# A change to a kernel

A Trainium2 kernel in raw Bass. Each change is traced through the code before it is run; then its result is given, and at the end why.

## The inputs

From the reference program:

~~~python
kernel_name = 'mk_gnn_preln_d4_gnn_r8_bb3ce4'
~~~

The reference program's inputs, by name, type and shape:

~~~text
x: float32 [6250, 64]
src: int32 [206250]
dst: int32 [206250]
edge_type_8: int32 [206250]
edge_weight: float32 [206250]
L0_gnn_W: float32 [64, 64]
L0_gnn_att_src: float32 [4, 16]
L0_gnn_att_dst: float32 [4, 16]
L0_gnn_bias: float32 [64]
L0_gnn_gamma: float32 [64]
L0_gnn_beta: float32 [64]
L1_gnn_weight: float32 [64, 64]
L1_gnn_bias: float32 [64]
L2_gnn_W: float32 [64, 64]
L2_gnn_b: float32 [64]
L3_gnn_basis1: float32 [4, 64, 64]
L3_gnn_comp1: float32 [8, 4]
L3_gnn_root1: float32 [64, 64]
L3_gnn_bias1: float32 [64]
L3_gnn_basis2: float32 [4, 64, 64]
L3_gnn_comp2: float32 [8, 4]
L3_gnn_root2: float32 [64, 64]
L3_gnn_bias2: float32 [64]
~~~

## The kernel

This version passes the check below. Parts that the changes do not touch are left out, as marked.

~~~python
import concourse.bass as bass
from concourse import mybir
from contextlib import ExitStack
NODES = 6250
EDGES = 206250
DIM = 64
HEADS = 4
CH = DIM // HEADS
RELS = 8
BASES = 4
SLOPE = 0.2
EPS = 1e-5
P = 128
WINDOWS = -(-NODES // P)
# ... lines 15 to 17 left out
LASTW = WINDOWS - 1
# ... lines 19 to 31 left out
CPW = WINDOWS + 1
COLV = WINDOWS + 2
GS = (10, 8, 8, 8, 8, 8)
G0 = (0, 10, 18, 26, 34, 42)
NG = len(GS)
assert sum(GS) == CPW
# ... lines 38 to 48 left out
def is_zero(dx):
    return isinstance(dx, int) and dx == 0
def gnn_stack(nc, x, src, dst, etype, eweight, w0, att_src, att_dst, bias0, gamma0, beta0, w1t, b1, w2t, b2,
              basis1, comp1, root1, bias1, basis2, comp2, root2, bias2, out):
    f32, i32, bf16 = mybir.dt.float32, mybir.dt.int32, mybir.dt.bfloat16
    ALU, ACT, AX = mybir.AluOpType, mybir.ActivationFunctionType, mybir.AxisListType
# ... lines 55 to 60 stand in the diff
        def sb(name, shape, dt=f32):
            return ctx.enter_context(nc.sbuf_tensor(name, shape, dt))
        def sem(name):
            return ctx.enter_context(nc.semaphore(name))
# ... lines 65 to 78 left out
        csA = sb("csA", [P, WINDOWS * CPW], bf16)
        cdtA = sb("cdtA", [P, WINDOWS * CPW], bf16)
        cdA = sb("cdA", [P, WINDOWS * CPW], bf16)
        ewB = sb("ewB", [P, WINDOWS * CPW])
        csA3, cdtA3, cdA3 = (v[:, :].rearrange("p (w c) -> p w c", w=WINDOWS) for v in (csA, cdtA, cdA))
        typS = Y[:, :, :].rearrange("p w c -> p (w c)")[:, 0:WINDOWS * CPW // 2].bitcast(bf16)
# ... lines 85 to 100 left out
        pidx = sb("pidx", [P, 6])
# ... lines 102 to 121 left out
        arena = sb("arena", [P, ARENA // 4])
# ... lines 123 to 125 left out
        class Carve:
            def __init__(self, at=0):
                self.at = at
            def take(self, n, dt=f32):
                size = n * (2 if dt is bf16 else 4)
                size = -(-size // 32) * 32
                a = self.at
                self.at += size
                assert self.at <= ARENA, self.at
                v = arena[:, a // 4:(a + size) // 4]
                if dt is not f32:
                    v = v.bitcast(dt)
                return v[:, 0:n]
# ... lines 139 to 151 left out
        cv = Carve()
# ... lines 153 to 155 left out
        rec_at = cv.at
        rec = cv.take(ECOLS * REC, bf16)
        rec3 = rec.rearrange("p (j f) -> p j f", f=REC)
        raw_at = cv.at
        E = cv.take(NJ * (EW + 3), bf16).rearrange("p (j c) -> p j c", j=NJ)
        cv.at = max(cv.at, raw_at + 3 * 6464)
        small_at = cv.at
# ... lines 163 to 165 left out
        keym, rank, rk, w2c, isd, gd, t37, r2, colv, slot, oe, oscan, zero37, u37 = (cv.take(NJ) for _ in range(14))
# ... lines 167 to 171 left out
        cdS = cv.take(3 * CPW, bf16).rearrange("p (t c) -> p t c", t=3)
        cb = cv.take(CPW, bf16)
        tcode = cv.take(2 * P, bf16)
        rc = Carve(raw_at)
        srcI, dstI, typI = (rc.take(COLS, i32) for _ in range(3))
# ... lines 177 to 183 left out
        fs, fe, fz = (rc.take(4 * WINDOWS)[0:32].rearrange("p (t w) -> p t w", t=4) for _ in range(3))
        f1, f2, f3, f4 = (rc.take(WINDOWS)[0:32] for _ in range(4))
        cnt_junk = rc.take(WINDOWS * CPW, bf16)
        cv = Carve()
        BC = [cv.take(2 * GS[0] * P, bf16) for _ in range(3)]
        OT = [cv.take(2 * GS[0] * P, bf16) for _ in range(3)]
        OD = [cv.take(GS[0] * P, bf16).rearrange("p (k n) -> p k n", n=P) for _ in range(3)]
        W3W = PARTS * (DIM + HEADS)
        W3 = [cv.take(GS[0] * W3W, bf16).rearrange("p (k c) -> p k c", c=W3W) for _ in range(2)]
        WV = DIM + HEADS
        Wf = [cv.take(GS[0] * WV).rearrange("p (k c) -> p k c", c=WV) for _ in range(2)]
        Rf = [cv.take(GS[0] * WV).rearrange("p (k c) -> p k c", c=WV) for _ in range(2)]
        mx = [cv.take(GS[0] * HEADS).rearrange("p (k c) -> p k c", c=HEADS) for _ in range(2)]
        cdw = cv.take(CPW)
# ... lines 198 to 203 left out
        cv = Carve()
        CD = [cv.take(GS[0] * P, bf16).rearrange("p (k n) -> p k n", n=P) for _ in range(3)]
        CS = [cv.take(GS[0] * P, bf16).rearrange("p (k n) -> p k n", n=P) for _ in range(3)]
        AB = [cv.take(GS[0] * P, bf16) for _ in range(3)]
        ccs, ccd = cv.take(CPW), cv.take(CPW)
        c_OM = cv.take(MC * P, bf16).rearrange("p (m n) -> p m n", m=MC)
        c_part = cv.take(WIDE)
        c_Gm = cv.take(MC * DIM).rearrange("p (m c) -> p m c", m=MC)
        c_Rm = cv.take(MC * DIM).rearrange("p (m c) -> p m c", m=MC)
# ... lines 213 to 219 stand in the diff
        RG = [cv.take(GS[0] * RW, bf16).rearrange("p (k c) -> p k c", c=RW) for _ in range(2)]
        r_cdw = cv.take(CPW)
        r_OM = cv.take(MC * 2 * P, bf16).rearrange("p (m n) -> p m n", m=MC)
        r_Gm = cv.take(MC * DIM).rearrange("p (m c) -> p m c", m=MC)
# ... lines 224 to 229 left out
        cv = Carve(2 * HTN)
        qsrc, qdst, qtyp, qew, qrel = (cv.take(COLS) for _ in range(5))
# ... lines 232 to 240 left out
        late_at = cv.at
# ... lines 242 to 248 left out
        qI = [rc.take(COLS, i32) for _ in range(2)]
        s_load, s_edges, s_x, s_xtail = sem("s_load"), sem("s_edges"), sem("s_x"), sem("s_xtail")
        s_dstrow = sem("s_dstrow")
        s_wts, s_wts3, s_wr = sem("s_wts"), sem("s_wts3"), sem("s_wr")
        s_const, s_pool, s_dve = sem("s_const"), sem("s_pool"), sem("s_dve")
        s_var, s_std, s_centered, s_squared = sem("s_var"), sem("s_std"), sem("s_centered"), sem("s_squared")
        s_h, s_h1, s_hrest, s_h2, s_hparts = sem("s_h"), sem("s_h1"), sem("s_hrest"), sem("s_h2"), sem("s_hparts")
        s_w, s_hT, s_hTc, s_y, s_yc = sem("s_w"), sem("s_hT"), sem("s_hTc"), sem("s_y"), sem("s_yc")
        s_stat, s_statT, s_statD, s_statA, s_runs = (sem(n) for n in (
            "s_stat", "s_statT", "s_statD", "s_statA", "s_runs"))
        s_c0, s_c0T, s_keys = sem("s_c0"), sem("s_c0T"), sem("s_keys")
        s_self, s_pself, s_t0, s_th = sem("s_self"), sem("s_pself"), sem("s_t0"), sem("s_th")
        s_held, s_table, s_begin, s_out = sem("s_held"), sem("s_table"), sem("s_begin"), sem("s_out")
        k_step, k_cum, k_pref, k_rank, k_free = (sem(n) for n in ("k_step", "k_cum", "k_pref", "k_rank", "k_free"))
        k_pool, k_ov, k_ovp, k_oe, k_slot = (sem(n) for n in ("k_pool", "k_ov", "k_ovp", "k_oe", "k_slot"))
        k_exp, k_perm, k_code, k_ew, k_cd = (sem(n) for n in ("k_exp", "k_perm", "k_code", "k_ew", "k_cd"))
# ... lines 265 to 277 stand in the diff
        q_gath = [[sem(f"q{n}_gath{s}") for s in range(STOP)] for n in range(6)]
        q_zp, q_zt, q_zc, q_zo = sem("q_zp"), sem("q_zt"), sem("q_zc"), sem("q_zo")
        KINDS = ("attention", "count", "weight", "relation", "relation")
        NN = WINDOWS * NG
# ... lines 282 to 290 left out
        def _(sp):
            sp.dma_start(X[:, 0:LASTW, :],
                         x[0:LASTW * P, :].rearrange("(w p) c -> p w c", p=P)).then_inc(s_x, 16)
            sp.wait_ge(s_xtail, 1)
            sp.dma_start(X[0:TAIL, LASTW, :], x[LASTW * P:NODES, :]).then_inc(s_x, 16)
            sp.dma_start(dstB_i, dst[0:1, :].to_broadcast((P, COLS))).then_inc(s_dstrow, 16)
            sp.dma_start(dstI, dst).then_inc(s_edges, 16)
            sp.dma_start(srcI, src).then_inc(s_edges, 16)
            sp.dma_start(typI, etype).then_inc(s_edges, 16)
            sp.dma_start(ewraw, eweight).then_inc(s_edges, 16)
            for n, v in enumerate((bias0, gamma0, beta0, b1, b2, bias1, bias2)):
                sp.dma_start(rows[:, n, :], v.rearrange("(a c) -> a c", a=1).to_broadcast((P, DIM))).then_inc(s_wts3, 16)
            for n, (b, c, rt) in enumerate(((basis1, comp1, root1), (basis2, comp2, root2))):
                for half in (slice(0, DIM), slice(DIM, P)):
                    sp.dma_start(basis[half, n, :, :], b.rearrange("b i o -> i b o")).then_inc(s_wts3, 16)
                    sp.dma_start(Wr[half, n, RELS, :], rt).then_inc(s_wts3, 16)
                sp.dma_start(comp[:, n, :, :].rearrange("p r b -> p (r b)"),
                             c.rearrange("r b -> (r b)").rearrange("(a c) -> a c", a=1)
                             .to_broadcast((P, RELS * BASES))).then_inc(s_wts3, 16)
            with sp.Fori(0, WINDOWS) as d:
                sp.wait_ge(k_tcode, d + 2)
                sp.dma_start(codes[bass.ds(d, 1)].rearrange("o t c n -> c (o t) n"),
                             tcode[0:CPW, :].rearrange("c (t n) -> c t n", t=2)).then_inc(k_tdma, 16)
            sp.wait_ge(s_t0, 1)
            sp.dma_start(t0.rearrange("(w p) c -> p w c", p=P), Y[:, :, :]).then_inc(s_table, 16)
            sp.wait_ge(s_runs, 1)
            runs = sp.value_load(runs_i[0:1, 0:1], min_val=1, max_val=2)
            sp.wait_ge(k_tdma, 16 * (WINDOWS + 1))
            with sp.If(runs > 1):
                for to, of in ((qrel.bitcast(i32), src), (qI[0], dst), (qI[1], etype), (qew, eweight)):
# ... lines 321 to 347 stand in the diff
            sp.dma_start(out[LASTW * P:NODES, :], X[0:TAIL, LASTW, :]).then_inc(s_load, 16)
            sp.wait_ge(s_load, 32)
            sp.wait_ge(s_table, 16 * 6)
        @block.gpsimd
        def _(pool):
# ... lines 353 to 365 left out
            made = 0
            for n in range(2):
                for b in range(BASES):
                    of_base = basis[:, n, b, :][:, None, :].to_broadcast((P, RELS, DIM))
                    of_relation = comp[:, n, :, b][:, :, None].to_broadcast((P, RELS, DIM))
# ... lines 371 to 373 left out
                    made += 1
                    pool.wait_ge(s_wr, made)
                    if b > 0:
                        pool.tensor_tensor(total, total, term, ALU.add).then_inc(s_wr, 1)
                        made += 1
                        pool.wait_ge(s_wr, made)
            PA, PC = 24, 3
            at = [None, 0]
            def plink(ins, hold=False):
                at[1] += 1
                ins.then_inc(k_pool, 1)
                pool.wait_ge(k_pool, at[0] + at[1])
                if hold:
                    pool.sem_inc(s_held, 1)
            def places(dx, first):
                at[0], at[1] = (0 if first else dx * (PA + PC) - PC), 0
                c = pool.value_load(c0i[0:1, bass.ds(dx, 1)], min_val=0, max_val=COLS - 1)
                plink(pool.tensor_tensor(w2c, w2[:, bass.ds(c, NJ)], pbase[:, 0:1].to_broadcast((P, NJ)), ALU.add))
                plink(pool.tensor_copy(tgc, tg32[:, bass.ds(c, NJ)]), True)
                plink(pool.tensor_scalar(isd, w2c, pbase[:, 1:2], None, ALU.is_equal))
# ... lines 394 to 420 left out
                plink(pool.tensor_scalar(u37, colv, -1.0, float(CPW), ALU.mult, ALU.add))
# ... lines 422 to 424 left out
                assert at[1] == PA
            def untyped_codes(dx, base):
                at[0], at[1] = base, 0
# ... lines 428 to 433 left out
                assert at[1] == PC
            pool.wait_ge(s_keys, 1)
            places(0, True)
            with pool.Fori(1, WINDOWS) as d:
# ... lines 438 to 442 left out
            def gather_all(n, table, width, by, tables, both=False):
                pool.wait_ge(s_table, 16 * tables)
                with pool.Fori(0, WINDOWS) as w:
                    with pool.Fori(0, COLS // STOP) as i:
                        for s in range(STOP):
# ... lines 448 to 452 left out
                            if both:
# ... lines 454 to 468 left out
            def split_few(of, rest, to, v, hi, mid, lo):
                mlink(pool.tensor_copy(to[:, :, hi:hi + v], of))
                mlink(pool.tensor_tensor(rest, of, to[:, :, hi:hi + v], ALU.subtract))
# ... lines 472 to 474 left out
            def lowest(order, dx, g, v):
                n = dx * NG + g
                sz = GS[g]
                pool.wait_ge(f_mid, order * NN + n + 1)
                pool.tensor_tensor(W3[g % 2][:, 0:sz, 2 * v:3 * v], Rf[g % 2][:, 0:sz, 0:v],
                                   W3[g % 2][:, 0:sz, v:2 * v], ALU.subtract).then_inc(f_low, 1)
            def few_bc(a, n):
                return a[:, :, None].to_broadcast((P, MC, n))
            pool.wait_ge(s_table, 16 * 2)
            pool.wait_ge(s_begin, 1)
            with pool.If(runs > 1):
                gather_all(1, t0, WIDE, 0, 2, True)
            with pool.Else():
# ... lines 488 to 490 left out
                for g in range(NG):
# ... lines 492 to 496 left out
                    if g == 4:
                        pool.wait_ge(f_mexp, 1)
                        for h in range(HEADS):
                            mlink(pool.tensor_tensor(
                                Wm[:, :, h * CH:(h + 1) * CH], Gm[:, :, h * CH:(h + 1) * CH],
                                Wm[:, :, DIM + h:DIM + h + 1].to_broadcast((P, MC, CH)), ALU.mult))
                        split_few(Wm, Gm[:, :, 0:WV], W3m, WV, 0, WV, 2 * WV)
                with pool.Fori(1, WINDOWS) as d:
# ... lines 505 to 507 left out
            pool.wait_ge(s_begin, 2)
# ... lines 509 to 516 left out
            pool.wait_ge(s_begin, 3)
# ... lines 518 to 531 left out
            for n in (3, 4):
                pool.wait_ge(s_table, 16 * (n + 2))
                pool.wait_ge(s_begin, n + 1)
# ... lines 535 to 545 left out
        def _(act):
            for n, v in enumerate((att_src, att_dst)):
                act.dma_start(att[:, n, :], v.rearrange("h c -> (h c)").rearrange("(a c) -> a c", a=1)
                              .to_broadcast((P, DIM))).then_inc(s_wts, 16)
# ... lines 550 to 600 left out
            def evict_turned(dx):
                act.wait_ge(k_tr, dx + 2)
                act.wait_ge(k_tdma, dx * 16 + 16)
                act.activation(tcode[0:CPW, :], psb[5][0:CPW, 0:2 * P], ACT.Copy).then_inc(k_tcode, 1)
# ... lines 605 to 624 left out
            def highest(order, dx, g, v):
                n = dx * NG + g
                act.wait_ge(f_whole, 2 * order * NN + n + 3)
                act.wait_ge(f_scat, 2 * order * NN + n + 2)
                act.activation(W3[g % 2][:, 0:GS[g], 0:v], Wf[g % 2][:, 0:GS[g], 0:v], ACT.Copy).then_inc(f_high, 1)
            def middle(order, dx, g, v):
                n = dx * NG + g
                act.wait_ge(f_rest, order * NN + n + 1)
# ... lines 633 to 638 left out
            act.wait_ge(s_begin, 1)
# ... lines 640 to 664 left out
            act.wait_ge(s_begin, 2)
            with act.If(runs < 2):
                with act.Fori(0, WINDOWS) as d:
                    for g in range(NG):
                        n = d * NG + g
                        act.wait_ge(f_gath, n + NN + 4)
                        act.wait_ge(f_scat, n + NN + 1)
# ... lines 672 to 679 left out
            act.wait_ge(s_begin, 3)
# ... lines 681 to 689 left out
            for n in (3, 4):
                o = n - 3
                act.wait_ge(s_begin, n + 1)
                with act.If(runs < 2):
                    def gathered(dx, g):
                        for i in range(GS[g] // 2):
                            q = G0[g] // 2 + i
                            act.wait_ge(r_gath, dx * (CPW // 2) + (o * WINDOWS * (CPW // 2) + q + 1))
                            if i == 0:
                                act.wait_ge(r_scat, dx * NG + (o * NN + g + 1))
                            act.activation(RG[g % 2][:, 2 * i:2 * i + 2, :].rearrange("p k c -> p (k c)"),
                                           ps[q % 2][:, 0:2 * RW], ACT.Copy).then_inc(r_ev, 1)
# ... lines 702 to 713 left out
                    def relate(dx, first, last):
                        for g in range(NG):
                            if g < NG - 1:
                                gathered(dx, g + 1)
                            elif not last:
                                gathered(dx + 1, 0)
                            if not first:
# ... lines 721 to 731 left out
                    with act.Fori(1, LASTW) as d:
# ... lines 733 to 741 left out
        def _(pe):
            def turn(n):
                width = (WIDE, DIM, DIM)[n]
                hT = hT_first if n == 0 else hT_later
                def flips(c):
                    v = n * CHUNKS + c
                    pe.wait_ge(s_hparts, 4 * n + (1 if c < 4 else 2))
# ... lines 749 to 780 left out
            def prefix(dx, j, first):
                pe.wait_ge(k_cum, dx * NJ + j + 1)
                here, i = ring_before(j, 4)
                if here or not first:
# ... lines 785 to 792 left out
            def permute(dx, j):
                pe.wait_ge(k_exp, dx * NJ + j + 1 + NJ)
                if j == 0 and not is_zero(dx):
# ... lines 796 to 802 left out
            def turn_codes(dx):
# ... lines 804 to 806 left out
                pe.transpose(psb[5][0:CPW, 0:P], cdS[:, 0, :], identb[:, :])
                pe.transpose(psb[5][0:CPW, P:2 * P], cdS[:, 2, :], identb[:, :]).then_inc(k_tr, 1)
            def sort_body(dx, first, last):
                for t in range(NJ + LAG):
# ... lines 811 to 816 left out
                    if t == 22 and not first:
# ... lines 818 to 821 left out
            with pe.Fori(1, LASTW) as d:
# ... lines 823 to 843 left out
            def add_all(n, v):
                with pe.Fori(0, WINDOWS) as w:
                    with pe.Fori(0, COLS) as i:
# ... lines 847 to 866 left out
            with pe.If(runs > 1):
                with pe.Fori(0, WINDOWS) as w:
                    with pe.Fori(0, COLS) as i:
# ... lines 870 to 872 left out
                                  start=False, stop=True).then_inc(q_mm, 1)
            pe.sem_inc(f_gath, 3)
            pe.sem_inc(f_scat, 3)
            def gather(order, dx, g, attends):
# ... lines 877 to 883 stand in the diff
                    to = bank_at(g, k)
                    for a in range(PARTS):
                        if c < WINDOWS:
                            rhs = Hp[:, c, a * v:(a + 1) * v]
                        else:
                            rhs = Hp[:, bass.ds(dx, 1), a * v:(a + 1) * v].rearrange("p w c -> p (w c)")
                        last = pe.matmul(to[:, 0:v], OT[g % 3][:, k * P:(k + 1) * P], rhs, start=(a == 0),
                                         stop=(a == PARTS - 1 and not attends))
                    if attends:
                        for a in range(PARTS):
                            last = pe.matmul(to[:, DIM:WIDE], OT[g % 3][:, (sz + k) * P:(sz + k + 1) * P],
                                             tab[:, bass.ds(dx * 24 + a * 8, 8)], start=False, stop=(a == PARTS - 1))
                last.then_inc(f_gath, 1)
            def scatter(order, dx, g, v, used):
# ... lines 898 to 900 left out
                pe.wait_ge(f_low, n + (order * NN + 3))
                pe.wait_ge(f_ohd, n + (2 * order * NN + 1))
# ... lines 903 to 914 left out
            def edge_pass(order, v, used, attends):
                def body(dx, last):
                    for g in range(NG):
                        if g < NG - 2:
                            gather(order, dx, g + 2, attends)
                        elif not last:
                            gather(order, dx + 1, g + 2 - NG, attends)
                        scatter(order, dx, g, v, used)
                gather(order, 0, 0, attends)
                gather(order, 0, 1, attends)
                with pe.Fori(0, LASTW) as d:
                    body(d, False)
                body(LASTW, True)
            pe.wait_ge(s_begin, 1)
# ... lines 929 to 932 left out
            def build(dx, g):
                n = dx * NG + g
                pe.wait_ge(f_ohd, n + (NN + 1))
                pe.wait_ge(f_whole, n + (NN + 1))
# ... lines 937 to 940 left out
                last.then_inc(f_gath, 1)
            def apply(dx, g):
# ... lines 943 to 945 left out
                pe.wait_ge(f_whole, n + (NN + 3))
                if g % 3 == 0:
                    pe.wait_ge(f_accout, dx * 2 + (2 * WINDOWS + h + 1))
                for k in range(GS[g]):
                    c = G0[g] + k
# ... lines 951 to 961 left out
            pe.wait_ge(s_begin, 2)
            with pe.If(runs > 1):
                add_all(2, DIM + 1)
            with pe.Else():
                build(0, 0)
                def count(dx, last):
                    for g in range(NG):
                        if g < NG - 1:
                            build(dx, g + 1)
                        elif not last:
                            build(dx + 1, 0)
                        apply(dx, g)
                with pe.Fori(0, LASTW) as d:
                    count(d, False)
                count(LASTW, True)
            turn(1)
            pe.wait_ge(s_begin, 3)
            with pe.If(runs > 1):
                add_all(3, WIDE)
            with pe.Else():
                edge_pass(1, DIM, 3 * DIM + 8, False)
            turn(2)
            for n in (3, 4):
                o = n - 3
                pe.wait_ge(s_begin, n + 1)
                with pe.If(runs > 1):
                    add_all(n + 1, RELS * DIM)
                with pe.Else():
# ... lines 990 to 996 stand in the diff
                            if not (is_zero(dx) and q < 2 and o == 0):
                                pe.wait_ge(r_ev, pairs + (q if q == 0 else q - 1))
                            for k in (2 * i, 2 * i + 1):
                                c = G0[g] + k
                                rhs = Hp[:, c, 0:RW] if c < WINDOWS else \
                                    Hp[:, bass.ds(dx, 1), 0:RW].rearrange("p w c -> p (w c)")
                                last = pe.matmul(ps[q % 2][:, (k % 2) * RW:(k % 2 + 1) * RW],
                                                 rOT[g % 3][:, k * P:(k + 1) * P], rhs, start=True, stop=True)
                            last.then_inc(r_gath, 1)
                    def scatter_typed(one_hot, rows_of, starts, stops):
                        for b in range(2):
                            for q in range(4):
                                last = pe.matmul(ps[2 + q][:, b * RW:(b + 1) * RW],
                                                 one_hot[32 * q:32 * q + 32, b * P:(b + 1) * P],
# ... lines 1011 to 1013 left out
                    def scatter_rows(dx, g):
                        n6 = dx * NG + g
                        pe.wait_ge(r_ev, dx * (CPW // 2) + (o * WINDOWS * (CPW // 2) + (G0[g] + GS[g]) // 2))
                        pe.wait_ge(r_oh, n6 + (o * NN + 1))
# ... lines 1018 to 1021 left out
                        last.then_inc(r_scat, 1)
                        if g == NG - 1:
# ... lines 1024 to 1027 left out
                            last.then_inc(r_sum, 1)
# ... lines 1029 to 1050 left out
                    def relate(dx, first, last):
                        for g in range(NG):
                            if g < NG - 1:
                                gather_rows(dx, g + 1)
                            elif not last:
                                gather_rows(dx + 1, 0)
                            if not first:
# ... lines 1058 to 1067 left out
                    with pe.Fori(1, LASTW) as d:
# ... lines 1069 to 1074 left out
        def _(dve):
# ... lines 1076 to 1080 left out
            def bc(a, n):
                return a[:, :, None].to_broadcast((*a.shape, n)) if len(a.shape) == 2 else \
                    a[:, :, :, None].to_broadcast((*a.shape, n))
            def along(n, m=WINDOWS):
                return rows[:, n, :][:, None, :].to_broadcast((P, m, DIM))
# ... lines 1086 to 1103 left out
            def split_h():
# ... lines 1105 to 1110 left out
                for h, ws in enumerate(HALVES):
                    dve.wait_ge(s_h2, 2 * n + h + 1)
                    dve.tensor_tensor(Hp[:, ws, 0:DIM], tmp[:, ws, :], Hp[:, ws, 2 * DIM:3 * DIM],
                                      ALU.subtract).then_inc(s_hparts, 1)
# ... lines 1115 to 1151 left out
            link(dve.tensor_copy(pidx[:, 0:1], pidx_i[:, :]))
            link(dve.tensor_scalar(pidx[:, 1:2], pidx[:, 0:1], 1.0, None, ALU.add))
            link(dve.tensor_scalar(pidx[:, 2:3], pidx[:, 0:1], float(P), None, ALU.mult))
            link(dve.tensor_scalar(pidx_i[:, :], pidx_i[:, :], 5, None, ALU.arith_shift_right))
            link(dve.tensor_copy(pidx[:, 4:5], pidx_i[:, :]))
            link(dve.tensor_scalar(pidx[:, 3:4], pidx[:, 4:5], 2.0, None, ALU.mult))
            link(dve.tensor_scalar(winrow[:, :], iota[:, 0:WINDOWS], float(P), None, ALU.mult))
            link(dve.tensor_scalar(before_b[:, :], iota[:, 0:P], pidx[:, 0:1], None, ALU.is_gt))
# ... lines 1160 to 1165 left out
            link(dve.tensor_scalar(w2[:, 0:COLS], dstB, pidx[:, 2:3], 0.0, ALU.is_lt, ALU.add, accum_out=c0f[:, 0:1]))
# ... lines 1167 to 1232 left out
            at = [None, 0]
            def klink(ins):
                at[1] += 1
                ins.then_inc(k_step, 1)
                dve.wait_ge(k_step, at[0] + at[1])
# ... lines 1238 to 1243 left out
            def cumulate(dx, j, first):
# ... lines 1245 to 1249 left out
                if j == 0:
                    dve.tensor_scalar(cum[:, 0, :], iotab[:, 0:KEYS], keym[:, 0:1], None, ALU.is_equal).then_inc(k_cum, 1)
# ... lines 1252 to 1262 left out
            def expand(dx, j):
# ... lines 1264 to 1272 left out
                dve.tensor_scalar(OS[:, j % CRING, :], iotab[:, 0:P], slot[:, j:j + 1], None,
                                  ALU.is_equal).then_inc(k_exp, 1)
            def evict_weights(dx):
                dve.wait_ge(k_code, dx + 1)
                by_field = ps[4][:, 2 * COLV:EW].rearrange("p (f c) -> p c f", f=3)[:, 0:CPW, :]
                dve.tensor_reduce(ewB[:, bass.ds(dx * CPW, CPW)], by_field, AX.X, ALU.add).then_inc(k_ew, 1)
# ... lines 1279 to 1352 left out
            link(dve.tensor_tensor(mtyp8[:, :, :], iota[:, 0:8][:, None, :].to_broadcast((P, MC, 8)), bc(m_typ, 8),
                                   ALU.is_equal))
# ... lines 1355 to 1369 left out
            link(dve.tensor_copy(amax[:, :, :], stA[:, 0:4][:, None, :].to_broadcast((P, WINDOWS, HEADS))))
# ... lines 1371 to 1380 left out
            def highest_scores():
# ... lines 1382 to 1387 left out
                four = ident[:, None, :].to_broadcast((P, HEADS, P))
# ... lines 1389 to 1391 left out
                with dve.Fori(0, WINDOWS) as w:
                    with dve.Fori(0, COLS // STOP) as i:
                        for s in range(STOP):
                            count = index_column(0, w, i, s)
                            dve.tensor_scalar(qSf, iota[:, 0:P], qrel[:, bass.ds(i * STOP + s, 1)], None, ALU.is_equal)
# ... lines 1397 to 1411 left out
            def every_edge(n, kind, v):
                dve.tensor_copy(qrel, qsrc if kind == "count" else qdst)
                settle()
                with dve.Fori(0, WINDOWS) as w:
                    if kind == "relation":
                        dve.memset(qZ, 0.0)
                    with dve.Fori(0, COLS // STOP) as i:
                        for s in range(STOP):
                            col = bass.ds(i * STOP + s, 1)
                            count = index_column(n, w, i, s)
                            dve.tensor_scalar(qS, iotab[:, 0:P], qrel[:, col], None, ALU.is_equal)
                            dve.wait_ge(q_gath[n][s], (w * (COLS // STOP) + i + 1) * (32 if kind == "attention" else 16))
                            if kind == "attention":
# ... lines 1425 to 1434 left out
                            elif kind == "count":
                                dve.tensor_copy(qW[:, 0:DIM], qG[:, 0:DIM])
                                dve.memset(qW[:, DIM:DIM + 1], 1.0)
                            elif kind == "weight":
                                dve.tensor_scalar(qW[:, 0:DIM], qG[:, 0:DIM], qew[:, col], None, ALU.mult)
                                dve.tensor_scalar(qW[:, DIM:WIDE], iota[:, 0:RELS], qtyp[:, col], None, ALU.is_equal)
                            else:
                                dve.tensor_scalar(q8, iota[:, 0:RELS], qtyp[:, col], None, ALU.is_equal)
                                settle()
                                dve.tensor_tensor(qW.rearrange("p (r c) -> p r c", r=RELS),
                                                  qG[:, 0:DIM][:, None, :].to_broadcast((P, RELS, DIM)),
# ... lines 1446 to 1457 left out
                            if kind == "relation":
# ... lines 1459 to 1465 left out
                    if kind == "relation":
# ... lines 1467 to 1519 left out
            link(dve.tensor_copy(agg[:, :, DIM:WV], pself))
            link(dve.tensor_tensor(X[:, :, :], X[:, :, :], along(2), ALU.add))
            dve.sem_inc(s_begin, 1)
            def flink(ins):
# ... lines 1524 to 1542 stand in the diff
                def one_hots(dx, g):
                    if g == 0:
                        flink(dve.tensor_copy(cdw, cdA3[:, bass.ds(dx, 1), :].rearrange("p w c -> p (w c)")))
                    dve.wait_ge(f_scat, dx * NG + (2 * order * NN + g + 1))
                    for k in range(GS[g]):
                        last = dve.tensor_scalar(OD[g % 3][:, k, :], iotab1[:, 0:P], cdw[:, G0[g] + k:G0[g] + k + 1], None,
                                                 ALU.is_equal)
                    last.then_inc(f_ohd, 1)
                def scores(dx, g):
                    dve.wait_ge(f_gath, dx * NG + (2 * order * NN + g + 4))
# ... lines 1553 to 1558 left out
                def weigh(dx, g):
                    n = dx * NG + (order * NN + g)
                    m = GS[g] // 2
                    if attends:
# ... lines 1563 to 1569 left out
                    else:
                        dve.wait_ge(f_gath, dx * NG + (2 * order * NN + g + 4))
                        for h in range(2):
                            ks = slice(h * m, (h + 1) * m)
                            w = ewB[:, bass.ds(dx * CPW + (G0[g] + h * m), m)]
# ... lines 1575 to 1577 left out
                def rest(dx, g):
                    n = dx * NG + (order * NN + g)
                    sz = GS[g]
                    dve.wait_ge(f_high, n + 1)
                    if counts:
                        t = typS[:, bass.ds(dx * CPW + G0[g], sz)]
                        dve.tensor_tensor(W3[g % 2][:, 0:sz, 3 * DIM:3 * DIM + RELS],
                                          iotab[:, 0:RELS][:, None, :].to_broadcast((P, sz, RELS)), bc(t, RELS),
                                          ALU.is_equal)
# ... lines 1587 to 1589 left out
                def evict(dx, h):
                    if h == 0:
                        dve.wait_ge(f_scat, dx * NG + (2 * order * NN + 3 + 3))
# ... lines 1593 to 1603 left out
                def few(dx):
                    for m in range(MC):
                        last = dve.tensor_scalar(OM[:, m, :], iotab[:, 0:P],
                                                 mrel[:, bass.ds(dx, 1), m:m + 1].rearrange("p w c -> p (w c)"), None,
                                                 ALU.is_equal)
                    last.then_inc(f_ohm, 1)
# ... lines 1610 to 1619 stand in the diff
                                scores(dx, g + 1)
                            one_hots(dx, g + 1)
                        elif not last:
                            if attends:
                                scores(dx + 1, 0)
                            one_hots(dx + 1, 0)
                        if g == 2 and not first:
                            evict(dx - 1, 1)
                        if g == 3:
                            few(dx)
                            if attends and first:
                                dve.wait_ge(f_mmx, 1)
                                dve.tensor_tensor(Dm[:, :, 0:HEADS], Dm[:, :, 0:HEADS], Dm[:, :, HEADS:8],
                                                  ALU.max).then_inc(f_mmx, 1)
# ... lines 1634 to 1642 stand in the diff
                body(0, True, False)
                with dve.Fori(1, LASTW) as d:
                    at[0], at[1] = d * S + (ofs + 1 - h_links), 0
                    body(d, False, False)
                at[0], at[1] = LASTW * S + (ofs + 1 - h_links), 0
                body(LASTW, False, True)
# ... lines 1649 to 1652 left out
            with dve.If(runs > 1):
                every_edge(1, "attention", WV)
            with dve.Else():
                dve.sem_inc(f_oht, 3)
                dve.sem_inc(f_whole, 2)
                dve.sem_inc(f_accout, 2)
                edge_pass(0, OFS[0], WV, 2, True)
            link(dve.reciprocal(ns[:, 0, :, :], agg[:, :, DIM:WV]))
            t4d = tmp[:, :, :].rearrange("p w (h c) -> p w h c", h=HEADS)
            link(dve.tensor_tensor(t4d, w4d, bc(ns[:, 0, :, :], CH), ALU.mult))
            link(dve.tensor_tensor(Hn[:, :, :], Hn[:, :, :], tmp[:, :, :], ALU.add))
            center(Hn[:, :, :])
            link(dve.tensor_tensor(tmp[:, :, :], tmp[:, :, :], bch(st[:, 2, :]), ALU.mult))
            link(dve.tensor_tensor(tmp[:, :, :], tmp[:, :, :], along(1), ALU.mult))
# ... lines 1667 to 1673 left out
            dve.sem_inc(s_begin, 1)
            def count_pass(ofs):
                def codes_of(dx):
                    flink(dve.tensor_copy(ccs[:, 0:WINDOWS], csA3[:, :, bass.ds(dx, 1)].rearrange("p w c -> p (w c)")))
                    flink(dve.tensor_copy(ccs[:, WINDOWS:CPW], csA3[:, bass.ds(dx, 1), WINDOWS:CPW].rearrange("p w c -> p (w c)")))
                    flink(dve.tensor_copy(ccd[:, 0:WINDOWS], cdA3[:, :, bass.ds(dx, 1)].rearrange("p w c -> p (w c)")))
                    flink(dve.tensor_copy(ccd[:, WINDOWS:CPW], cdA3[:, bass.ds(dx, 1), WINDOWS:CPW].rearrange("p w c -> p (w c)")))
                def one_hots(dx, g):
                    dve.wait_ge(f_gath, dx * NG + (NN + g + 1))
                    for k in range(GS[g]):
                        dve.tensor_scalar(CD[g % 3][:, k, :], iotab1[:, 0:P], ccd[:, G0[g] + k:G0[g] + k + 1], None,
                                          ALU.is_equal)
                        last = dve.tensor_scalar(CS[g % 3][:, k, :], iotab1[:, 0:P], ccs[:, G0[g] + k:G0[g] + k + 1], None,
                                                 ALU.is_equal)
                    last.then_inc(f_ohd, 1)
                def evict(dx, h):
                    if h == 0:
                        dve.wait_ge(f_scat, dx * NG + (NN + 3 + 3))
# ... lines 1692 to 1701 left out
                def few(dx):
                    for m in range(MC):
                        last = dve.tensor_scalar(c_OM[:, m, :], iotab[:, 0:P],
                                                 msrel[:, bass.ds(dx, 1), m:m + 1].rearrange("p w c -> p (w c)"), None,
                                                 ALU.is_equal)
                    last.then_inc(f_ohm, 1)
                def body(dx, first):
                    codes_of(dx)
                    for g in range(NG):
                        one_hots(dx, g)
                        if g == 2 and not first:
                            evict(dx - 1, 1)
                        if g == 3:
                            few(dx)
                        if g == 5:
                            evict(dx, 0)
                at[0], at[1] = ofs, 0
                body(0, True)
                with dve.Fori(1, WINDOWS) as d:
                    at[0], at[1] = d * 10 + (ofs - 3), 0
                    body(d, False)
                at[0], at[1] = ofs + 10 * WINDOWS - 3, 0
# ... lines 1724 to 1742 left out
            link(dve.tensor_scalar(typS, cdtA[:, :], float(P), pidx[:, 3:4], ALU.is_gt, ALU.add))
            link(dve.tensor_tensor(X[:, :, :], X[:, :, :], along(4), ALU.add))
            dve.sem_inc(s_begin, 1)
# ... lines 1746 to 1758 left out
            def relation_pass(o, ofs):
                def one_hots(dx, g):
                    if g == 0:
                        if not is_zero(dx):
                            dve.wait_ge(r_oh, dx * NG + o * NN)
                        flink(dve.tensor_copy(r_cdw, cdtA3[:, bass.ds(dx, 1), :].rearrange("p w c -> p (w c)")))
                    dve.wait_ge(r_scat, dx * NG + (o * NN + g + 1))
                    for k in range(GS[g]):
                        last = dve.tensor_scalar(RO[g % 2][:, k, :], iotab1[:, :], r_cdw[:, G0[g] + k:G0[g] + k + 1], None,
                                                 ALU.is_equal)
                    last.then_inc(r_oh, 1)
                def take_sums(dx):
                    dve.wait_ge(r_sum, dx + (o * WINDOWS + 1))
# ... lines 1772 to 1786 left out
                def few(dx):
                    for m in range(MC):
                        for b, bit in enumerate((m_b0, m_b1)):
                            last = dve.tensor_scalar(r_OM[:, m, b * P:(b + 1) * P], iotab[:, 0:P],
                                                     mrel[:, bass.ds(dx, 1), m:m + 1].rearrange("p w c -> p (w c)"),
                                                     bit[:, m:m + 1], ALU.is_equal, ALU.mult)
                    last.then_inc(f_ohm, 1)
                def body(dx, first, last):
# ... lines 1795 to 1804 stand in the diff
                            one_hots(dx + 1, 0)
                        if g == 1 and not first:
                            rest_of_sums(dx - 1)
                        if g == 3:
                            few(dx)
# ... lines 1810 to 1817 stand in the diff
                with dve.Fori(1, LASTW) as d:
                    at[0], at[1] = d * 2 + ofs, 0
                    body(d, False, False)
                at[0], at[1] = LASTW * 2 + ofs, 0
                body(LASTW, False, True)
# ... lines 1823 to 1828 left out
            link(dve.tensor_tensor(X[:, :, :], X[:, :, :], along(6), ALU.add))
            for n in (3, 4):
                dve.sem_inc(s_begin, 1)
                with dve.If(runs > 1):
# ... lines 1833 to 1839 stand in the diff
                if n == 3:
                    dve.wait_ge(s_table, 16 * 5)
                    link(dve.tensor_tensor(tmp[:, :, :], wide, along(5), ALU.add))
                    for ws in HALVES:
# ... lines 1844 to 1852 left out
def kernel(**inputs):
# ... lines 1854 to 1863 left out
    for name in _INS:
# ... lines 1865 to 1875 left out
        args.append(nc.dram_tensor(f"in_{name}", a.shape, _mybir.dt.from_np(a.dtype), kind="ExternalInput").ap())
    args.append(nc.dram_tensor("out_x", (NODES, DIM), _mybir.dt.float32, kind="ExternalOutput").ap())
# ... lines 1878 to 1880 left out
~~~

## The check

Each version is built for the chip and then run in the instruction-level simulator with its race detector on. The run must end, and the outputs must be finite and agree with the reference within bounds. A version can fail by a data race, a semaphore race, a deadlock, NaN or inf, wrong values, a read of memory that it has not written, or a refusal by the build. The simulator fills memory that was never written with NaN and refuses most reads of bytes that still belong to an earlier tile. The race detector takes semaphore waits and drains, with what follows from them, as order. Queue order serves between TensorE's matmuls and transposes, except in the row-tile case below; on another engine it does not order a compute instruction's write after an earlier compute instruction's read, whatever the distance. It also counts as data races, when nothing orders them, two engines on one PSUM bank and 32-partition quadrant, reads included; two matmuls from different row tiles of one tiling mode into one bank and quadrant; and two Pool instructions in which different Q7 cores both read or both write the same 16 partitions, the cores being counted from each operand's start partition. A wait on an engine's compute instruction covers its earlier compute instructions. Most reads of SBUF or PSUM bytes last written under another tensor's name are refused, padding included.

## Change 1, to the kernel above

~~~diff
--- before.py
+++ after.py
@@ -55,6 +55,7 @@
     t0 = nc.dram_tensor("rows_l0", (ROWS, WIDE), f32, kind="Internal").ap()
     td = nc.dram_tensor("rows_dst", (ROWS, 8), f32, kind="Internal").ap()
     th = [None] + [nc.dram_tensor(f"rows_h{n}", (ROWS, DIM), f32, kind="Internal").ap() for n in range(1, 5)]
+    hots = nc.dram_tensor("hots", (WINDOWS, P, CPW * P), bf16, kind="Internal").ap()
     codes = nc.dram_tensor("codes", (WINDOWS, 2, CPW, P), bf16, kind="Internal").ap()
     ctx = ExitStack()
     with ctx:
@@ -213,7 +214,6 @@
         CW = PARTS * DIM + 1
         c_W3m = cv.take(MC * CW, bf16).rearrange("p (m c) -> p m c", m=MC)
         cv = Carve()
-        rBC = [cv.take(GS[0] * P, bf16) for _ in range(3)]
         rOT = [cv.take(GS[0] * P, bf16) for _ in range(3)]
         RO = [cv.take(GS[0] * 2 * P, bf16).rearrange("p (k n) -> p k n", n=2 * P) for _ in range(2)]
         RW = PARTS * DIM
@@ -265,13 +265,15 @@
         k_tr, k_tcode, k_tdma = sem("k_tr"), sem("k_tcode"), sem("k_tdma")
         k_fl, k_flp, k_oc, k_mi = sem("k_fl"), sem("k_flp"), sem("k_oc"), sem("k_mi")
         f_bc = [sem(f"f_bc{a}") for a in range(3)]
+        f_kept = [sem(f"f_kept{a}") for a in range(3)]
+        f_hot = [sem(f"f_hot{a}") for a in range(3)]
         f_oht, f_ohd, f_gath, f_whole, f_high, f_rest, f_mid, f_low = (sem(n) for n in (
             "f_oht", "f_ohd", "f_gath", "f_whole", "f_high", "f_rest", "f_mid", "f_low"))
         f_mx, f_exp, f_scat, f_sum, f_accout, f_ohm, f_step = (sem(n) for n in (
             "f_mx", "f_exp", "f_scat", "f_sum", "f_accout", "f_ohm", "f_step"))
         f_mg, f_mstep, f_mmx, f_mexp, f_misc = (sem(n) for n in ("f_mg", "f_mstep", "f_mmx", "f_mexp", "f_misc"))
-        r_oht, r_oh, r_gath, r_ev, r_scat, r_sum = (sem(n) for n in (
-            "r_oht", "r_oh", "r_gath", "r_ev", "r_scat", "r_sum"))
+        r_oh, r_gath, r_ev, r_scat, r_sum = (sem(n) for n in (
+            "r_oh", "r_gath", "r_ev", "r_scat", "r_sum"))
         z_free, z_s, z_hi, z_rest, z_mid, z_low, z_t, z_tc, z_out, z_done = (sem(n) for n in (
             "z_free", "z_s", "z_hi", "z_rest", "z_mid", "z_low", "z_t", "z_tc", "z_out", "z_done"))
         q_load, q_idx, q_in, q_mm, q_ei, q_eo = (sem(n) for n in ("q_load", "q_idx", "q_in", "q_mm", "q_ei", "q_eo"))
@@ -321,27 +323,56 @@
                     sp.dma_start(to, of).then_inc(q_load, 16)
             sp.wait_ge(s_t0, 2)
             sp.dma_start(td.rearrange("(w p) c -> p w c", p=P), dtab[:, :, :]).then_inc(s_table, 16)
-            def load_codes(order, both, at):
-                sp.wait_ge(s_begin, at + 1)
-                with sp.Fori(0, WINDOWS) as d:
+            def hots_of(dx, g):
+                return hots[bass.ds(dx, 1), :, G0[g] * P:(G0[g] + GS[g]) * P].rearrange("o p n -> (o p) n")
+            def keep(dx, g):
+                sp.dma_start(hots_of(dx, g), OT[g % 3][:, 0:GS[g] * P]).then_inc(f_kept[g % 3], 16)
+            def load_codes():
+                sp.wait_ge(s_begin, 1)
+                def body(dx, first):
                     for g in range(NG):
-                        n = d * NG + g
-                        made = f_oht if order < 2 else r_oht
-                        sp.wait_ge(made, (order % 2) * NN + n + 1)
-                        to = (BC if order < 2 else rBC)[g % 3]
-                        of = codes[bass.ds(d, 1), 0:2 if both else 1, G0[g]:G0[g] + GS[g], :]
-                        m = (2 if both else 1) * GS[g] * P
-                        sp.dma_start(to[:, 0:m].rearrange("p (t c) -> p t c", t=2 if both else 1),
+                        sp.wait_ge(f_oht, dx * NG + g + 1)
+                        of = codes[bass.ds(dx, 1), 0:2, G0[g]:G0[g] + GS[g], :]
+                        sp.dma_start(BC[g % 3][:, 0:2 * GS[g] * P].rearrange("p (t c) -> p t c", t=2),
                                      of.rearrange("o t k n -> o t (k n)")
-                                     .to_broadcast((P, 2 if both else 1, GS[g] * P))).then_inc(f_bc[g % 3], 16)
+                                     .to_broadcast((P, 2, GS[g] * P))).then_inc(f_bc[g % 3], 16)
+                        if g >= 3:
+                            keep(dx, g - 3)
+                        elif not first:
+                            keep(dx - 1, g + 3)
+                body(0, True)
+                with sp.Fori(1, WINDOWS) as d:
+                    body(d, False)
+                for g in range(3, NG):
+                    sp.wait_ge(f_oht, LASTW * NG + g + 4)
+                    keep(LASTW, g)
+                for a in range(3):
+                    sp.wait_ge(f_kept[a], 16 * 2 * WINDOWS)
+            def load_hots(order):
+                sp.wait_ge(s_begin, order + 1 if order > 1 else 3)
+                o = order - 2
+                def body(dx, first):
+                    for g in range(NG):
+                        if order == 1:
+                            sp.wait_ge(f_gath, dx * NG + (2 * NN + g + 1))
+                        elif g >= 3:
+                            sp.wait_ge(r_gath, dx * (CPW // 2) + (o * WINDOWS * (CPW // 2) + G0[g - 2] // 2))
+                        elif not first:
+                            sp.wait_ge(r_gath, dx * (CPW // 2) + (o * WINDOWS * (CPW // 2)
+                                                                  + (G0[g + 3] + GS[g + 3] - CPW) // 2))
+                        to = (OT if order == 1 else rOT)[g % 3]
+                        sp.dma_start(to[:, 0:GS[g] * P], hots_of(dx, g)).then_inc(f_hot[g % 3], 16)
+                body(0, True)
+                with sp.Fori(1, WINDOWS) as d:
+                    body(d, False)
             with sp.If(runs < 2):
-                load_codes(0, True, 0)
+                load_codes()
             for n in range(1, 5):
                 sp.wait_ge(s_th, n)
                 sp.dma_start(th[n].rearrange("(w p) c -> p w c", p=P), Hn[:, :, :]).then_inc(s_table, 16)
                 if n > 1:
                     with sp.If(runs < 2):
-                        load_codes(n - 1, False, n)
+                        load_hots(n - 1)
             sp.wait_ge(s_out, 1)
             sp.dma_start(out[0:LASTW * P, :].rearrange("(w p) c -> p w c", p=P),
                          X[:, 0:LASTW, :]).then_inc(s_load, 16)
@@ -877,7 +908,10 @@
                 n = dx * NG + g
                 v = WIDE if attends else DIM
                 sz = GS[g]
-                pe.wait_ge(f_oht, n + (order * NN + 4))
+                if attends:
+                    pe.wait_ge(f_oht, n + 4)
+                else:
+                    pe.wait_ge(f_hot[g % 3], dx * 32 + (g // 3 + 1) * 16)
                 pe.wait_ge(f_whole, n + (2 * order * NN + 1))
                 for k in range(sz):
                     c = G0[g] + k
@@ -990,7 +1024,7 @@
                     if o == 0:
                         pe.sem_inc(r_scat, 2)
                     def gather_rows(dx, g):
-                        pe.wait_ge(r_oht, dx * NG + (o * NN + g + 4))
+                        pe.wait_ge(f_hot[g % 3], dx * 32 + ((o + 1) * 2 * WINDOWS + g // 3 + 1) * 16)
                         for i in range(GS[g] // 2):
                             q = G0[g] // 2 + i
                             pairs = dx * (CPW // 2) + o * WINDOWS * (CPW // 2)
@@ -1524,19 +1558,14 @@
                 at[1] += 1
                 ins.then_inc(f_step, 1)
                 dve.wait_ge(f_step, at[0] + at[1])
-            def turned_one_hots(dx, g, order, both, one_hot, of):
-                made = f_oht if order < 2 else r_oht
-                dve.wait_ge(f_bc[g % 3], dx * 32 + (order * 2 * WINDOWS + g // 3 + 1) * 16)
-                m = (2 if both else 1) * GS[g] * P
-                if order < 2:
-                    dve.wait_ge(f_gath, dx * NG + (2 * order * NN + g + 1))
-                elif g >= 3:
-                    dve.wait_ge(r_gath, dx * (CPW // 2) + ((order - 2) * WINDOWS * (CPW // 2) + G0[g - 2] // 2))
-                elif order > 2 or not is_zero(dx):
-                    dve.wait_ge(r_gath, dx * (CPW // 2) + ((order - 2) * WINDOWS * (CPW // 2)
-                                                           + (G0[g + 3] + GS[g + 3] - CPW) // 2))
-                dve.tensor_scalar(one_hot[g % 3][:, 0:m], of[g % 3][:, 0:m], pidx[:, 1:2], None,
-                                  ALU.is_equal).then_inc(made, 1)
+            def turned_one_hots(dx, g):
+                dve.wait_ge(f_bc[g % 3], dx * 32 + (g // 3 + 1) * 16)
+                if g >= 3 or not is_zero(dx):
+                    dve.wait_ge(f_kept[g % 3], dx * 32 + g // 3 * 16)
+                dve.wait_ge(f_gath, dx * NG + g + 1)
+                m = 2 * GS[g] * P
+                dve.tensor_scalar(OT[g % 3][:, 0:m], BC[g % 3][:, 0:m], pidx[:, 1:2], None,
+                                  ALU.is_equal).then_inc(f_oht, 1)
             def edge_pass(order, ofs, v, h_links, attends):
                 S = 2 * h_links + 1
                 counts = not attends
@@ -1610,10 +1639,10 @@
                 def body(dx, first, last):
                     for g in range(NG):
                         weigh(dx, g)
-                        if g < NG - 3:
-                            turned_one_hots(dx, g + 3, order, attends, OT, BC)
-                        elif not last:
-                            turned_one_hots(dx + 1, g + 3 - NG, order, attends, OT, BC)
+                        if attends and g < NG - 3:
+                            turned_one_hots(dx, g + 3)
+                        elif attends and not last:
+                            turned_one_hots(dx + 1, g + 3 - NG)
                         rest(dx, g)
                         if g < NG - 1:
                             if attends:
@@ -1634,9 +1663,9 @@
                         if g == 5:
                             evict(dx, 0)
                 at[0], at[1] = ofs, 0
-                for g in range(3):
-                    turned_one_hots(0, g, order, attends, OT, BC)
                 if attends:
+                    for g in range(3):
+                        turned_one_hots(0, g)
                     scores(0, 0)
                 one_hots(0, 0)
                 at[0], at[1] = ofs + 1, 0
@@ -1795,10 +1824,6 @@
                     for g in range(NG):
                         if g == 0 and not first:
                             take_sums(dx - 1)
-                        if g < NG - 3:
-                            turned_one_hots(dx, g + 3, 2 + o, False, rOT, rBC)
-                        elif not last:
-                            turned_one_hots(dx + 1, g + 3 - NG, 2 + o, False, rOT, rBC)
                         if g < NG - 1:
                             one_hots(dx, g + 1)
                         elif not last:
@@ -1810,8 +1835,6 @@
                         if g == 5 and not first:
                             take_out(dx - 1)
                 at[0], at[1] = ofs, 0
-                for g in range(3):
-                    turned_one_hots(0, g, 2 + o, False, rOT, rBC)
                 one_hots(0, 0)
                 at[0], at[1] = ofs + 1, 0
                 body(0, True, False)
@@ -1833,7 +1856,6 @@
                     every_edge(n + 1, "relation", RELS * DIM)
                 with dve.Else():
                     if n == 3:
-                        dve.sem_inc(r_oht, 3)
                         dve.sem_inc(z_free, 1)
                         dve.sem_inc(z_done, 1)
                     relation_pass(n - 3, OFS[n])
~~~

### Trace

1. Hunks in order.
   - New DRAM tensor `hots` (WINDOWS, P, CPW*P) in bf16.
   - `rBC` leaves the arena, so `rOT` now starts at byte 0.
   - Semaphores `f_kept[3]` and `f_hot[3]` are added and `r_oht` is dropped.
   - SP: `load_codes` serves the attention pass only and stores its one-hots. `load_hots` reloads them into `OT` or `rOT`.
   - PE: `gather` and `gather_rows` wait on `f_hot`.
   - DVE: `turned_one_hots` runs in attention only and waits on `f_kept`. The edge and relation bodies lose their other calls, and `sem_inc(r_oht, 3)` goes.

2. DRAM shapes. 49 windows of 128 x 6400 (CPW = 50). `hots_of` gives [1, 128, GS*128]. In "(o p) n" the o stride is 128 rows, so the merge is regular. For g=0 the SBUF side is [128, 1280] bf16, equal in dtype and shape. Columns G0[g]*P to (G0+GS)*P tile 0..6400 without overlap. SP may issue plain copies.

3. What `keep` stores. `turned_one_hots` writes `OT[..][:, 0:2*GS*P]`, where the first half comes from `codes` t=0. The old unattended load took `0:1`, also t=0, with the same `pidx[:, 1:2]` compare. The stored half therefore equals what the later passes formerly computed.

4. Attention handshake. `f_oht` starts at 3, so after turning m it is m+4.
   - First trips: SP n=0,1,2 wait for 1,2,3 and load BC with no keep. At n=3, SP waits for 4 (turn 0 done), loads BC[0], then keeps 0.
   - DVE turn 3 waits for the second load on `f_bc[0]` (32) and `f_kept[0]` >= 16, meaning keep 0 has landed. It also waits for `f_gath` >= 4, meaning gather 0 is done. The order has no cycle, since SP loads before it keeps and needs only turn m-3.
   - Middle, dx=7, g=1: slot 1 needs `f_kept` >= 224 = 14 keeps, the last being (6,4). SP issues it in iteration (7,1) by `keep(dx - 1, g + 3)`.
   - Last: `for g in range(3, NG)` waits for 48*6+g+4, exactly the value after that turn. The drain `16 * 2 * WINDOWS` is 98 keeps per slot.
   Could two keeps of one slot fill the same count? Keep m follows turn m, which waited for keep m-3 in full, so no.

5. Is `OT` overwritten while a keep DMA reads it? The `f_kept` wait covers that, and `f_gath` covers PE. Does BC reload under the DVE read? `f_oht` n+1 proves turn n-3 is complete. Both hazards are ordered.

6. DRAM read after write. SP waits for all three `f_kept` at 1568 before any `load_hots`, so every stored byte has landed. The Trainium skill's DMA page says only the completion semaphore, not the queue, orders a DMA that reads what an earlier one wrote; that wait exists.

7. Weight pass. `f_gath` stands at 3+2*NN at its start, and gather n raises it to 2*NN+n+4. SP for n waits for 2*NN+n+1, which is gather n-3, the last reader of that slot. PE waits `dx * 32 + (g // 3 + 1) * 16`: 16 at (0,0), 32 at (0,3), 1568 at (48,3). The reload of a slot is issued only after the gather that consumed the previous full count, so no two loads share the semaphore in flight. `OT` occupies 15360..30720, which the count pass used for `AB` and its neighbours. SP's wait for `s_begin` >= 3 lies after that pass and `turn(1)`.

8. Relation counts. Two loads per window after weight give an offset of 98*16 per pass, matching `(o + 1) * 2 * WINDOWS`. For g=3, `G0[1]//2` = 5 is gather 0 complete. For g=0 with dx=1, the threshold is 25 + (26+8-50)//2 = 17 = (G0[3]+GS[3])/2, which is gather 3. For g=5, `G0[3]//2` = 13 is gather 2. All are exact.

9. The start of relation loads. The old waits were `s_begin` 4 and 5. The new expression gives order 2 -> 3 and order 3 -> 4, one lower. Can the first three loads hit live bytes? Before them SP waits `s_th` >= n, 3 or 4.
   - Order 2: `rOT` covers bytes 0..7680, which in the edge layout is `BC`. BC's last use is now in attention. The transposed rows of `turn(2)` may also lie low in the arena; their placement is left out. `th[3]` is the relation input (`s_table` 16*5), so its `Hn` depends on the weight pass and on `turn(2)` results, and PE reads of those rows precede `s_th` 3. The exact `s_th` increments and lines 1746 to 1758 and 1823 to 1828 are left out. No printed line between those points writes the arena's low bytes.
   - Order 3: no `r_gath` wait exists for g<3 on the first window, where the old code had one. `th[4]` needs relation 0 sums, taken after `r_sum`, which PE issues after every gather of that pass. The reads are finished.
   The lower threshold is therefore an early prefetch, ordered by data flow.

10. Ordering lost with the removed DVE waits. Relation: turn n+3 waited for gather n. `one_hots(dx, g + 1)` waits for `r_scat` at n+2 with a base of 2, which is scatter n-1. PE issues gather n before scatter n-1, and completion on TensorE follows program order, so the same fact is carried. Edge: `weigh` itself waits for `f_gath` of its own group. The removed calls contain no `flink`, so S = 2*h_links+1 and OFS remain true.

11. Arena and semaphores. Removing `rBC` frees 7680 bytes and moves later relation tiles down. Their writers shown (DVE `r_cdw`, RO, `r_OM`, ACT RG) run in the relation pass; RG starts after `s_begin`. Semaphores grow by 5 net. The total depends on STOP, which is left out. The largest `f_hot` value is 3*98*16 = 4704.

12. Slow branch, runs = 2. SP skips both loaders, and PE and DVE skip the matching waits, so nothing dangles. SP's early `s_begin` waits are only inside `If(runs < 2)`.

13. Weighing. Every printed count and slot closes. The riskiest new access is the first `rOT` load of each relation pass under the lowered `s_begin` threshold. It is held by `sp.wait_ge(s_th, n)`, whose producer is left out but must follow the previous pass. The forecast is a pass, with residual doubt on that unseen arena use and on the semaphore total.

Verdict before the run: it passes the check (chance of passing: 77 in 100).

### Result

The version failed with a data race.

~~~text
RaceCondition: Single-core race (core 0)
WRITE(arena) without proper synchronization with prior op READ(arena) that updates f_kept0 to 1568, but this WRITE only waited on f_kept0 >= 1552. The prior op is SDMA packets on HWDGE queue of SP (qSPDynamicHW) engines 0,1,2,3,4,5,6,7,8,9,10,11,12,13,14,15 (#660 on engine 0).
Prior Instruction I-225 :  SP DMACopy wait:S[f_oht]>=295 out=[dt.bfloat16@hots_set+39324928:[[6400, 128], [1, 1024]]] in=[dt.bfloat16@arena_set+7680:[[32768, 128], [1, 1024]]] queue=qSPDynamicHW mode=Copy oob_is_err=True cce_op=AluOpType.bypass single_packet=False ant_dge_precooked=True  update:S[f_kept0]+=16
Current Instruction I-2062 : ACT Activation wait:S[f_scat]>=R[Activation_tmp_2059] out=[dt.bfloat16@arena_set+7680:[[32768, 128], [1, 1280]]] in=[dt.float32@PS_set:[[4096, 128], [1, 1280]], 0, 1, 0] func=ActivationFunctionType.Copy  update:S[f_whole]++1
~~~

## Trying a fix

The prior op is SP's last `keep` of slot 0, reading `OT[0]` at bf16 offset 7680 and bringing `f_kept0` to 1568. The current op is ACT's count-pass write of `AB[0]`: `CD` and `CS` fill 2*3*1280 = 7680 elements before it. DVE's last slot-0 wait is 48*32+16 = 1552; only SP waits for 98*16 = 1568. So `s_begin` 2 reaches ACT without the last keep. The change's `keep` set this off. The final keep of slot 1 has the same gap towards `AB`, `ccs`, `ccd`. A repair can put all three totals before any count-pass writer. DVE's fast branch, after `edge_pass(0, ...)`, does this once, because `s_begin` 2 then carries it; the slow branch has no keeps.

~~~diff
--- before.py
+++ after.py
@@ -1687,4 +1687,6 @@
                 dve.sem_inc(f_accout, 2)
                 edge_pass(0, OFS[0], WV, 2, True)
+                for a in range(3):
+                    dve.wait_ge(f_kept[a], 16 * 2 * WINDOWS)
             link(dve.reciprocal(ns[:, 0, :, :], agg[:, :, DIM:WV]))
             t4d = tmp[:, :, :].rearrange("p w (h c) -> p w h c", h=HEADS)
~~~

Each slot gets exactly 98 keeps, so 1568 is reachable, and the last keeps need only `f_oht`, which DVE has already raised: no cycle. DVE's own writes and everything behind `s_begin` 2 now follow the reads. No space or semaphore is added. The remaining doubt is a hidden second fault, chiefly the first `rOT` loads under the lower `s_begin` threshold, whose safety likely rests on the left-out producers of `s_th`. Chance of passing: 83 in 100.

The patched version failed with a data race.

~~~text
RaceCondition: Single-core race (core 0)
READ(Hp) without proper synchronization with prior op WRITE(Hp) which is DVE instruction #23464, but this READ is only synchronized with DVE instructions through #23463.
Prior Instruction I-14945 : DVE TensorTensor wait:S[s_h2]>=13 out=[dt.bfloat16@Hp_set:[[10584, 128], [216, 28], [1, 64]]] in=[dt.float32@tmp_set:[[3136, 128], [1, 1792]], dt.bfloat16@Hp_set+128:[[10584, 128], [216, 28], [1, 64]]] op=AluOpType.subtract  update:S[s_hparts]++1
Current Instruction I-8534 :  PE Matmult wait:S[r_ev]>=1225 out=[dt.float32@PS_set:[[4096, 128], [1, 192]]] in=[dt.bfloat16@Hp_set:[[10584, 128], [1, 192]], dt.bfloat16@arena_set:[[32768, 128], [1, 128]]] start_tensor_calc=True stop_tensor_calc=True tile_size=(128, 128) tile_position=(0, 0) 
~~~

### A second try, on top of the first

The first try cured its race; a hidden one now shows. The PE gather waits for `r_ev` >= 1225 = 49*25, so it opens relation pass 1. The prior op, waiting for `s_h2` >= 13 = 2*6+0+1, is DVE #23464, `split_h`'s last write to the first half of `Hp`; PE is ordered only through #23463. The change replaced `r_oht`, which DVE raised after the split, by SP's `f_hot`. `s_begin` is a bare `sem_inc`, and likely nothing after this split waits for it; before the weight pass and relation 0, a printed `link` on `X` does. A DVE instruction issued after the split must order PE. `r_oh` of `one_hots(0, 0)` is one, at o*NN+1, and needs no gather of its own pass. The wait stands once, ahead of every gather.

~~~diff
--- before.py
+++ after.py
@@ -1024,4 +1024,5 @@
                     if o == 0:
                         pe.sem_inc(r_scat, 2)
+                    pe.wait_ge(r_oh, o * NN + 1)
                     def gather_rows(dx, g):
                         pe.wait_ge(f_hot[g % 3], dx * 32 + ((o + 1) * 2 * WINDOWS + g // 3 + 1) * 16)
~~~

A wait on the first `r_oh` of a pass covers both halves of the split before it. No cycle: `one_hots(0, 0)` needs `r_scat` 1 in pass 0, where `sem_inc(r_scat, 2)` precedes the wait, and NN+1 in pass 1, reached by pass 0's NN scatters. The count matches the one `scatter_rows` uses. What remains is a third fault at a left-out reader that leaned on the removed DVE turns. Chance of passing: 84 in 100.

The patched version passed the check.

The pass confirms that both reported races are closed, in the simulator and not on a chip. Both patches cure. The one on PE orders a little more than the race needs: each relation pass's first gather also waits for `r_cdw` and the first `RO`. So "A DVE instruction issued after the split must order PE" is too strong: waiting on `s_hparts` would do. "towards `AB`, `ccs`, `ccd`" overreaches: slot 1's final keep reads bytes 20480..22528, and `ccs` starts at 23040. That a `link` follows the earlier splits rests on left-out lines.

## Why change 1 failed

One new order was never made, and one old order was lost. The first rule is the message's: an engine that rewrites bytes that a DMA reads must be ordered after that read, for instance by inheriting its full count. The Trainium skill's DMA page agrees that completion is known only from the full semaphore count. Before the change no DMA read `OT`; its readers were PE's gathers, and DVE's waits on `f_gath` put them ahead of `s_begin`. A chip has no other printed order either. A late store would save count data in `hots` for later passes; whether timing ever loses is not run.

The second rule is that a bare `sem_inc` after an engine instruction does not prove that instruction complete. The increment has to ride on it or on a later one of the same engine, or come after a wait for it or a drain. `r_oht` rode on a DVE compare issued after the split, so PE's old wait ordered its `Hp` reads as well; SP's `f_hot` does not carry that split. The lowered `s_begin` thresholds stayed in the patched version and it passed, so the check does not need the old ones.

The trace in hindsight. Step 5 went wrong: "Both hazards are ordered." It tested `OT` only against the next turn inside the attention pass. The final keeps have no next turn, and step 4 took the "drain `16 * 2 * WINDOWS`" as an ending without asking which engine performs it. Step 6 used that drain rightly for the DRAM reloads, but it does not put the count pass's writes behind the keeps.

Step 7 even stated that `OT` lies at 15360..30720, "which the count pass used for `AB` and its neighbours", yet checked only the later reload against those bytes, not the outstanding stores before the count pass. Step 13's sentence "Every printed count and slot closes" was therefore false, and it ranked another access as the riskiest: the early `rOT` load, which the patched version keeps and which passed.

Step 10 weighed only the waits that DVE lost. It did not ask what PE lost when its wait on DVE's `r_oht` became one on SP's `f_hot`, although `gather_rows` reads `Hp`, which `split_h` writes on DVE. The second run showed that this gap was real.

To carry over. When a change adds a DMA that reads an arena tile, follow its last trips past the end of the pass: the engine that next writes those bytes under another layout must be ordered after those reads, for instance by inheriting the full completion count, and a drain on the issuing queue alone does not give another engine that. When a wait moves from one producer's semaphore to another's, list everything else that the old producer had finished by then, and find an order for each item that the consumer still needs.
